# A change to a kernel

A Trainium2 kernel in Tile. Each change is traced through the code before it is run; then its result is given, and at the end why.

## The inputs

The reference program's inputs, by name, type and shape:

~~~text
L0_attn_x: float32 [4, 512, 128]
L0_attn_in_proj_w: float32 [512, 128]
L0_attn_in_proj_b: float32 [512]
L0_attn_conv_w: float32 [256, 1, 4]
L0_attn_conv_b: float32 [256]
L0_attn_dt_w: float32 [256, 256]
L0_attn_dt_b: float32 [256]
L0_attn_A_log: float32 [256, 16]
L0_attn_B_w: float32 [16, 256]
L0_attn_B_b: float32 [16]
L0_attn_C_w: float32 [16, 256]
L0_attn_C_b: float32 [16]
L0_attn_D: float32 [256]
L0_attn_out_w: float32 [128, 256]
L0_attn_out_b: float32 [128]
L0_ffn_gate_w: float32 [128, 8]
L0_ffn_gate_b: float32 [8]
L0_ffn_w1: float32 [8, 128, 512]
L0_ffn_b1: float32 [8, 512]
L0_ffn_w2: float32 [8, 512, 128]
L0_ffn_b2: float32 [8, 128]
L1_attn_w_qkv: float32 [128, 384]
L1_attn_w_proj: float32 [128, 128]
L1_attn_b_proj: float32 [128]
L1_attn_ln_gamma: float32 [128]
L1_attn_ln_beta: float32 [128]
L1_ffn_gate_w: float32 [8, 128]
L1_ffn_w1: float32 [8, 128, 704]
L1_ffn_w2: float32 [8, 704, 128]
L1_ffn_w3: float32 [8, 128, 704]
L2_attn_w_in: float32 [384, 128]
L2_attn_w_out: float32 [128, 128]
L2_attn_ln_gamma: float32 [128]
L2_attn_ln_beta: float32 [128]
L2_ffn_gate_w: float32 [128, 8]
L2_ffn_w1: float32 [8, 128, 64]
L2_ffn_b1: float32 [8, 64]
L2_ffn_w2: float32 [8, 64, 128]
L2_ffn_b2: float32 [8, 128]
L3_attn_qkv_w: float32 [384, 128]
L3_attn_qkv_b: float32 [384]
L3_attn_out_w: float32 [128, 128]
L3_attn_out_b: float32 [128]
L3_ffn_Wg: float32 [128, 16]
L3_ffn_W1: float32 [16, 128, 256]
L3_ffn_b1: float32 [16, 256]
L3_ffn_W2: float32 [16, 256, 128]
L3_ffn_b2: float32 [16, 128]
~~~

## The kernel

This version passes the check below. Parts that the changes do not touch are left out, as marked.

~~~python
import math
from contextlib import ExitStack, contextmanager
import concourse.bass as bass
import concourse.tile as tile
import ml_dtypes
import numpy as np
from concourse import mybir
from concourse._compat import with_exitstack
F32 = mybir.dt.float32
BF16 = mybir.dt.bfloat16
I32 = mybir.dt.int32
AF = mybir.ActivationFunctionType
ALU = mybir.AluOpType
AX = mybir.AxisListType
PSUM = bass.MemoryType.PSUM
DRAM = bass.MemoryType.DRAM
P = 128
B, L, D = 4, 512, 128
N = B * L
NC = N // P
EPS = 1e-5
NEG = -1e10
H, HD = 16, 8
NG = H // 4
QSCALE = 1.0 / math.sqrt(HD)
SUM = HD
PARTS, FAR, SHIFT = 6, 6 * HD, 60
# ... lines 28 to 33 stand in the diff
SLOTS = E3 * CAP3
NSC = SLOTS // P
_COLS = {}
_at = 0
for _name, _n in (
    ("in_b", 4), ("conv_w", 2 * KCONV), ("conv_b", 2), ("dt_b", 2), ("A_log", 2 * STATE), ("D", 2),
    ("B_b", 1), ("C_b", 1), ("b1_0", E0 * 4), ("b1_2", E2 // 2), ("b1_3", E3 * 2), ("b2_3", E3), ("q_b", 1), ("k_b", 1),
):
    _COLS[_name] = (_at, _n)
    _at += _n
NCOLS = _at
_ROWS = {n: i for i, n in enumerate(("out_b0", "b_proj1", "gamma1", "beta1", "gamma2", "beta2", "v_b3", "out_b3", "gate_b0"))}
_CST = {}
_at = 0
for _name, _n in (
    ("ident", P), ("rot", P), ("tri", P), ("tri8", 64), ("tri4", 16),
    ("iota", E3), ("ysel", P),
):
# ... lines 52 to 57 stand in the diff
    def put(name, v):
        at, n = _CST[name]
        c[:, at : at + n] = v
    i = np.arange(P)
    put("ident", np.eye(P))
    rot = np.zeros((P, P))
    for d in range(0, P, 2):
        rot[d + 1, d] = -1.0
        rot[d, d + 1] = 1.0
    put("rot", rot)
    put("tri", i[None, :] < i[:, None])
    for name, e in (("tri8", 8), ("tri4", 4)):
        k = np.arange(e)
# ... lines 71 to 76 stand in the diff
    kb = np.zeros((P, L), f)
    qb = np.zeros((P, NG, 2, L), f)
    pos = np.arange(L)
    for j in range(2):
        kb[64 * j + SHIFT : 64 * j + SHIFT + 3] = 1.0
        for b in range(L // P):
            r = 64 * j + FAR + 3 * b
            inside = pos // P == b
            kb[r] = inside
# ... lines 86 to 88 left out
            for g in range(NG):
                for m in range(2):
                    slope = 0.5 ** (4 * g + 2 * m + j)
                    qb[r, g, m] = sign * slope * (pos // P - b) * P
                    qb[r + 1, g, m] = sign * slope * (pos % P)
                    qb[r + 2, g, m] = -sign * slope
    dist = -np.abs(i[:, None] - i[None, :])
    diag = dist[:, None, :] * (0.5 ** np.arange(H))[None, :, None]
    mask = np.where(i[None, :] <= i[:, None], 0.0, NEG)
    b = np.concatenate([np.eye(P)[:, None], mask[:, None], diag], axis=1).astype(ml_dtypes.bfloat16)
    sel2 = np.zeros((PARTS, E2, E2, FF2), f)
# ... lines 100 to 106 stand in the diff
    out = {"x": a["L0_attn_x"].reshape(N, D)}
    def t(x):
        return np.ascontiguousarray(x)
    def chunked(x, n):
        return t(x.reshape(n, P, -1).transpose(1, 0, 2))
    cols = np.zeros((P, NCOLS), f)
    def put(name, v):
        at, n = _COLS[name]
        cols[: v.shape[0], at : at + n] = v.reshape(v.shape[0], n)
# ... lines 116 to 133 left out
    rows = np.zeros((len(_ROWS), D), f)
# ... lines 135 to 145 left out
    bc = np.concatenate([np.repeat(a["L0_attn_B_w"], 8, axis=0), np.repeat(a["L0_attn_C_w"], 8, axis=0)])
    out["m_bc"] = chunked(bc.T, 2)
    out["m_out"] = chunked(a["L0_attn_out_w"].T, 2)
    def attn(i, q, k, v, o):
        out[f"a{i}_qk"] = t(np.stack([q.reshape(D, D).T, k.reshape(D, D).T], axis=1))
        out[f"a{i}_vo"] = t(np.stack([v, o], axis=1))
    w = a["L1_attn_w_qkv"].T.reshape(3, H, HD, D)
    attn(1, w[0], w[1], w[2].reshape(D, D).T, a["L1_attn_w_proj"])
    w = a["L2_attn_w_in"].reshape(3, H, HD, D)
    attn(2, w[0], w[1], w[2].reshape(D, D).T, a["L2_attn_w_out"].T)
# ... lines 156 to 162 stand in the diff
def kernel_body(ctx: ExitStack, tc: tile.TileContext, ap: dict):
    nc = tc.nc
    act, dve, pool, pe = nc.scalar, nc.vector, nc.gpsimd, nc.tensor
    cpool = ctx.enter_context(tc.tile_pool(name="const", bufs=1))
    keep = ctx.enter_context(tc.tile_pool(name="keep", bufs=1))
    small = ctx.enter_context(tc.tile_pool(name="small", bufs=2))
    dram = ctx.enter_context(tc.tile_pool(name="dram", bufs=1, space=DRAM))
# ... lines 170 to 172 left out
    def bank(tag="bank"):
        tag = tag if psum["split"] else "bank"
        return psum["one"].tile([P, 512], F32, tag=tag, name=tag, bufs=psum["bufs"].get(tag, 2))
    @contextmanager
    def banks(name, wides, split=False, **bufs):
        with ExitStack() as st:
            if wides:
                psum["wide"] = st.enter_context(tc.tile_pool(name=f"{name}w", bufs=wides, space=PSUM))
            psum["one"] = st.enter_context(tc.tile_pool(name=f"{name}o", bufs=2, space=PSUM))
# ... lines 182 to 191 left out
    rows = cpool.tile([P, len(_ROWS), D], F32, name="rows")
# ... lines 193 to 198 left out
    eps = cpool.tile([P, 1], F32, name="eps")
    dve.memset(eps, EPS)
    def const(name):
        at, n = _CST[name]
        return cst[:, at : at + n]
    def col(name, i=0):
        at, _ = _COLS[name]
        return cols[:, at + i : at + i + 1]
    def row(name, n=4):
# ... lines 208 to 213 stand in the diff
    nc.sync.dma_start(out=pick2, in_=ap["c_pick2"])
    def norm_stats(src):
        st = small.tile([P, NC, 6], F32, tag="ln_st", name="ln_st")
        mv = small.tile([P, NC, 2], F32, tag="ln_mv", name="ln_mv")
        for c in range(NC):
            dve.bn_stats(out=st[:, c, :], in_=src[:, c, :])
            dve.bn_aggr(out=mv[:, c, :], in_=st[:, c, :])
        ve = small.tile([P, NC], F32, tag="ln_ve", name="ln_ve")
        dve.tensor_scalar(ve, mv[:, :, 1], EPS, None, ALU.add)
# ... lines 223 to 231 left out
        return mv, r
    def normalize(dst, src, stats=None, chunks=range(NC)):
        mv, r = stats or norm_stats(src)
        for c in chunks:
            dve.tensor_scalar(dst[:, c, :], src[:, c, :], mv[:, c, 0:1], r[:, c : c + 1], ALU.subtract, ALU.mult)
    def transpose_chunks(dst, src, n, first=0):
        for q in range(first // 4, n // 4):
            pt = bank("py" if q % 2 and n == NC else "bank")
# ... lines 240 to 245 stand in the diff
        transpose_chunks(xnT, s, NC)
        return xnT
    def end_layer(i, s, y):
        act.activation(y, y, AF.Silu)
        half = NC // 2
        out = ap["out"].rearrange("(c p) d -> p c d", p=P) if i == 3 else None
        for h in range(2):
            cs = slice(h * half, (h + 1) * half)
            dve.tensor_tensor(s[:, cs, :], s[:, cs, :], y[:, cs, :], ALU.mult)
            dve.tensor_tensor(x[:, cs, :], x[:, cs, :], s[:, cs, :], ALU.add)
            if i == 3:
                nc.sync.dma_start(out=out[:, cs, :], in_=x[:, cs, :])
    def gate_logits(at, e, xnT):
        pg = bank()
# ... lines 260 to 273 stand in the diff
    def over_sum(dst, v, e, of=None):
        sm = small.tile([P, NC], F32, tag="g_sm", name="g_sm")
        dve.tensor_reduce(sm, v if of is None else of, AX.X, ALU.add)
        dve.reciprocal(sm, sm)
        dve.tensor_tensor(dst, v, bc(sm, e), ALU.mult)
    def top2(v, e, scratch):
        sh = [P, NC, e, e]
        other = v[:, :, None, :].to_broadcast(sh)
        own = v[:, :, :, None].to_broadcast(sh)
        gt, eq = scratch(sh), scratch(sh)
        dve.tensor_tensor(gt, other, own, ALU.is_gt)
        dve.tensor_tensor(eq, other, own, ALU.is_equal)
        tri = const(f"tri{e}").rearrange("p (a b) -> p a b", b=e)[:, None, :, :].to_broadcast(sh)
        dve.tensor_tensor(eq, eq, tri, ALU.mult)
        dve.tensor_tensor(gt, gt, eq, ALU.add)
        sel = small.tile([P, NC, e], F32, tag="t2_sel", name="t2_sel")
        dve.tensor_reduce(sel, gt, AX.X, ALU.add)
        dve.tensor_scalar(sel, sel, 2.0, None, ALU.is_lt)
        return sel
    def weighted_bias(acc, cw, b2, e):
        for q in range(NC // 4):
# ... lines 295 to 301 stand in the diff
                pe.matmul(pa[:, i * P : (i + 1) * P], cwT[:, i * P : (i + 1) * P], b2, start=True, stop=True)
            act.copy(acc[:, 4 * q : 4 * q + 4, :], pa.rearrange("p (c d) -> p c d", d=D))
    def add_weighted(acc, py, cw, tb, e, first=False):
        for i in range(4):
            c = 4 * tb + i
            src = py[:, i * P : (i + 1) * P]
            if first:
                dve.tensor_scalar(acc[:, c, :], src, cw[:, c, e : e + 1], None, ALU.mult)
            else:
                dve.scalar_tensor_tensor(acc[:, c, :], src, cw[:, c, e : e + 1], acc[:, c, :], ALU.mult, ALU.add)
    def moe0_gate(xnT, scratch):
        lg, pv = gate_logits(0, E0, xnT)
# ... lines 314 to 316 left out
        sel = top2(lg, E0, scratch)
        ex = exp_shifted(lg, E0)
        dve.tensor_tensor(ex, ex, sel, ALU.mult)
        cw = small.tile([P, NC, E0], F32, tag="cw", name="cw")
        over_sum(cw, ex, E0)
        yield cw
    class Experts:
        def __init__(self, fp, xnT, cw, acc):
            self.fp, self.xnT, self.cw, self.acc = fp, xnT, cw, acc
            self.steps = [(e, tb) for e in range(E0) for tb in range(4)]
            self.w, self.h = {}, {}
        def load(self, e):
            if e < E0 and e not in self.w:
                w1 = self.fp.tile([P, FF0], F32, tag="w1", name="w1")
                nc.sync.dma_start(out=w1, in_=ap["f0_w1"][e])
                w2 = self.fp.tile([P, 4, D], F32, tag="w2", name="w2")
                nc.sync.dma_start(out=w2, in_=ap["f0_w2"][e].rearrange("(f p) d -> p f d", p=P))
                self.w[e] = (w1, w2)
# ... lines 335 to 345 left out
        def output(self, k):
            e, tb = self.steps[k]
            h, w2 = self.h.pop(k), self.w[e][1]
            py = bank("py")
            for i in range(4):
                cs = slice(i * P, (i + 1) * P)
                for f in range(4):
                    pe.matmul(py[:, cs], h[:, f, cs], w2[:, f, :], start=(f == 0), stop=(f == 3))
            return lambda: add_weighted(self.acc, py, self.cw, tb, e)
    def layer0(ctx0, mp, fp, s_out, acc):
# ... lines 356 to 370 left out
        xnT = keep.tile([P, N], F32, name="xnT")
        at, n = _COLS["A_log"]
# ... lines 373 to 415 left out
            w1 = mp.tile([P, L], F32, tag="w1", name="w1")
# ... lines 417 to 440 left out
        st = [{} for _ in tiles]
        last = len(tiles)
# ... lines 443 to 459 left out
                dve.tensor_tensor(dBx, batch[tiles[n][0]]["B"], st[n][1], ALU.mult)
# ... lines 461 to 480 left out
        def back(b):
            po = bank()
            for i in range(4):
                cs = slice(i * P, (i + 1) * P)
                for o in range(2):
                    pe.matmul(po[:, cs], batch[b][f"yz{o}"][:, cs], w_out[:, o, :], start=(o == 0), stop=(o == 1))
            return lambda: dve.tensor_tensor(
                s_out[:, 4 * b : 4 * b + 4, :], po.rearrange("p (c d) -> p c d", d=D), row("out_b0"), ALU.add
            )
# ... lines 490 to 504 left out
        engines = {mybir.EngineType.PE, mybir.EngineType.Activation, mybir.EngineType.DVE, mybir.EngineType.Pool}
        with tc.manual_schedule(engines=engines | {mybir.EngineType.SP}):
# ... lines 507 to 527 left out
            for n in range(LEAD + AHEAD):
                fetch(n, 0, AHEAD)
                if n == LEAD - 1:
                    cw = next(gate)
# ... lines 532 to 535 left out
            ex = Experts(fp, xnT, cw, acc)
            ex.load(0)
            drive(0)
            for n in range(last):
# ... lines 540 to 553 left out
                if n % 8 == 1:
                    experts(n // 4)
                    if r == 9 and b + 1 < B:
                        after(0, silus, b + 1)
                    after(0, exp_ln)
                if r == 10 and b:
# ... lines 560 to 565 stand in the diff
                if n % 4 == 3 and n > 3:
                    sum_states(n // 4 - 1)
                while later.get(n):
                    fn, args = later[n].pop(0)
                    fn(*args)
            sum_states(last // 4 - 1)
            while any(later.values()):
                now += 1
                while later.get(now):
# ... lines 575 to 581 stand in the diff
        nc.sync.dma_start(out=wvo, in_=ap[f"a{i}_vo"])
        causal = i == 1
        kinds = ("q", "k")
        if i == 2:
            kinds = ("q", "k", "qr", "kr")
            rope = lp.tile([P, 2, L], F32, name="rope")
            nc.sync.dma_start(out=rope, in_=ap["c_rope"])
# ... lines 589 to 596 left out
        last = len(groups)
        st = [{} for _ in groups]
        outs = {}
        def pair(lhs, rhs, n, m, blk, lo, hi, rows, own):
            ps = wide()
            cs = slice(blk * P, (blk + 1) * P)
# ... lines 603 to 610 left out
        def values(b):
            vt = vaug[b % 2]
            pv = bank()
            for c in range(4):
                cs = slice(b * L + c * P, b * L + (c + 1) * P)
# ... lines 616 to 623 left out
        def split(t, d, b):
# ... lines 625 to 627 left out
            tt(t, t, d[:, :, 0, :], ALU.subtract)
            yield
            cp(d[:, :, 1, :], t)
            tt(d[:, 0, 2, :], t[:, 0, :], d[:, 0, 1, :], ALU.subtract)
            tt(d[:, 1, 3, :], t[:, 1, :], d[:, 1, 1, :], ALU.subtract)
            cp(d[:, 0, 3:5, :], d[:, 0, 0:1, :].to_broadcast([P, 2, L]))
            cp(d[:, 1, 2:6:3, :], d[:, 1, 0:1, :].to_broadcast([P, 2, L]))
            yield
            cp(d[:, 0, 5, :], d[:, 0, 1, :])
# ... lines 637 to 642 stand in the diff
                pe.matmul(w[:, m, :], wqk[:, m, :], xnT[:, ts], start=True, stop=True)
            t = lp.tile([P, 2, L], F32, tag="qk", name="qk")
            if i == 3:
                act.activation(t[:, 0, :], w[:, 0, :], AF.Identity, bias=qbs, scale=QSCALE)
                act.activation(t[:, 1, :], w[:, 1, :], AF.Identity, bias=col("k_b"))
            else:
                act.activation(t[:, 0, :], w[:, 0, :], AF.Identity, scale=QSCALE)
                act.copy(t[:, 1, :], w[:, 1, :])
# ... lines 651 to 654 left out
            if i == 2:
# ... lines 656 to 664 left out
                parts.append((r, lp.tile([P, 2, PARTS, L], BF16, tag="rparts", name="rparts")))
# ... lines 666 to 708 left out
            rows = lp.tile([12, L], BF16, tag="rows", name="rows", bufs=2)
# ... lines 710 to 720 left out
                s[kc] = lp.tile([P, 4, L], F32, tag="at", name="at", bufs=3)
# ... lines 722 to 743 left out
        def finish(n):
# ... lines 745 to 749 left out
            pt = bank()
# ... lines 751 to 765 left out
            o = outs.pop(b)
            oT = lp.tile([P, L], F32, tag="oT", name="oT")
            transpose_chunks(oT, o, 4)
            yield 1
            pp = bank()
            for c in range(4):
                pe.matmul(pp[:, c * P : (c + 1) * P], oT[:, c * P : (c + 1) * P], wvo[:, 1, :], start=True, stop=True)
            ppv = pp.rearrange("p (c d) -> p c d", d=D)
            sb = s_io[:, 4 * b : 4 * b + 4, :]
# ... lines 775 to 780 stand in the diff
            engines |= {mybir.EngineType.Pool, mybir.EngineType.SP}
        ahead, lead = {1: (8, 12), 2: (0, 8), 3: (7, 11)}[i]
        jobs = []
        free, went = [None], [False]
        def aside():
            free[0] = next(beside, None)
        def slot(k, second=False):
            bank_left = True
            for job in sorted(jobs, key=lambda j: j[0]):
                if job[0] <= k and bank_left:
                    got = next(job[1], None)
                    if got is None:
                        jobs.remove(job)
# ... lines 794 to 799 stand in the diff
                i == 2 or not second or not was
            ):
                aside()
                went[0] = True
        def begins(k):
            n, r = divmod(k + lead, 4)
            if r == 0 and n < last and (n % NG or n == 0):
                spread(n)
            if r == 2 and n < last and n % NG == 0 and n:
# ... lines 809 to 811 left out
        def step(k):
            begins(k)
            f = k + ahead
            for m in range(2):
                if f < 4 * last:
                    first_pass(f // 4, f % 4, m)
                if m == 1 and k > 0:
                    apply((k - 1) // 4, (k - 1) % 4)
                    if k % 4 == 0:
                        jobs.append([k + 1, finish(k // 4 - 1)])
                if k >= 0:
                    probabilities(k // 4, k % 4, m)
                if m == 0:
                    slot(k)
            if i != 2 and f % 4 == 3 and f < 4 * last:
                stages = shift(f // 4)
                next(stages)
# ... lines 829 to 834 stand in the diff
            for k in range(-lead, -ahead):
                begins(k)
            for k in range(-ahead, 4 * last):
                step(k)
            apply(last - 1, 3)
            jobs.append([k, finish(last - 1)])
            while jobs:
                k += 1
                slot(k)
            for _ in beside:
                pass
    def post_norm(i, s):
        normalize(s, s)
        for q in range(4):
# ... lines 849 to 892 stand in the diff
        w2 = fp.tile([P, E2 // 2, D], F32, name="w2")
        nc.sync.dma_start(out=w2, in_=ap["f2_w2"].rearrange("(g e) h d -> (e h) g d", e=2))
        b2 = fp.tile([PARTS * E2, D], BF16, name="b2")
        left = fp.tile([PARTS * E2, D], F32, name="left")
        for k in range(PARTS):
            nc.sync.dma_start(out=left[k * E2 : (k + 1) * E2, :], in_=ap["f2_b2"])
        yield
        part = fp.tile([PARTS * E2, D], BF16, name="part")
        dve.memset(b2, 0.0)
        for k in range(3):
            dve.tensor_copy(part, left)
# ... lines 904 to 909 stand in the diff
        ex = exp_shifted(lg, E2)
        yield
        over_sum(ex, ex, E2)
        yield
        both = fp.tile([P, 2, NC, E2, E2], F32, tag="h", name="t2")
        halves = [both[:, k] for k in range(2)]
        sel = top2(ex, E2, lambda sh: halves.pop())
        yield
        dve.tensor_tensor(ex, ex, sel, ALU.mult)
        tw = small.tile([P, NC], F32, tag="tw", name="tw")
        dve.tensor_reduce(tw, ex, AX.X, ALU.add)
        cw = small.tile([P, NC, E2], F32, tag="cw", name="cw")
# ... lines 922 to 930 left out
        for tb in range(4):
            ts = slice(tb * L, (tb + 1) * L)
            pt = psum["one"].tile([P, 2 * L], BF16, tag="bank", name="bank", bufs=psum["bufs"]["bank"])
            rows = PARTS * E2
            for i in range(4):
                pe.transpose(
                    pt[:rows, i * P : (i + 1) * P], cw6[:, 4 * tb + i].rearrange("p s e -> p (s e)"), ident_bf
                )
            cwT = fp.tile([rows, L], BF16, tag="cwT", name="cwT")
            dve.tensor_copy(cwT, pt[:rows, :L])
            yield
            h = fp.tile([P, E2 // 2, L], F32, tag="h", name="h")
            phs = [wide() for _ in range(2)]
            for g in range(E2 // 2):
                wg = w1[:, 2 * g : 2 * g + 2, :].rearrange("p e h -> p (e h)")
# ... lines 946 to 952 stand in the diff
                pe.matmul(pw, sel2[:, g, :], cwT, start=True, stop=True)
                dve.tensor_tensor(h[:, g, :], h[:, g, :], pw, ALU.mult)
                if g % 2:
                    yield
            for i in range(4):
                cs = slice(i * P, (i + 1) * P)
                py = bank()
                pe.matmul(py[:, :D], cwT[:, cs], b2, start=True, stop=False)
                for g in range(E2 // 2):
                    pe.matmul(py[:, :D], h[:, g, cs], w2[:, g, :], start=False, stop=g == E2 // 2 - 1)
                dve.tensor_copy(acc[:, 4 * tb + i, :], py[:, :D])
                yield
# ... lines 965 to 972 stand in the diff
        lg, pv = gate_logits(E0 + E1 + E2, E3, xnT)
        act.copy(lg, pv)
        ex = exp_shifted(lg, E3)
        over_sum(ex, ex, E3)
        ve = rp.tile([P, 2, NC], F32, name="ve")
        dve.tensor_reduce(ve[:, 0, :], ex, AX.X, ALU.max)
        dve.tensor_tensor(ex, ex, bc(ve[:, 0, :], E3), ALU.is_equal)
        dve.tensor_tensor(ex, ex, const("iota")[:, None, :].to_broadcast([P, NC, E3]), ALU.mult)
        dve.tensor_reduce(ve[:, 1, :], ex, AX.X, ALU.min)
        dve.tensor_scalar(ve[:, 1, :], ve[:, 1, :], float(E3), None, ALU.add)
        pt = bank()
# ... lines 984 to 994 left out
        for _ in range(4):
            yield "free"
        yield
        rk = rp.tile([P, NC, 3], F32, name="rk")
# ... lines 999 to 1038 left out
        def load(e):
            if e < E3:
                w1 = rp.tile([P, FF3], F32, tag="w1", name="w1", bufs=2)
                nc.sync.dma_start(out=w1, in_=ap["f3_w1"][e])
                w2 = rp.tile([P, 2, D], F32, tag="w2", name="w2", bufs=3)
                nc.sync.dma_start(out=w2, in_=ap["f3_w2"][e].rearrange("(f p) d -> p f d", p=P))
                w[e] = (w1, w2)
        load(0)
        for _ in range(4):
# ... lines 1048 to 1075 left out
            xb = rp.tile([P, 2, CAP3], F32, tag="xb", name="xb", bufs=3)
# ... lines 1077 to 1089 left out
        def output(e):
            xb, _ = hid.pop(e)
            py = bank()
            for f in range(2):
                pe.matmul(py[:, :CAP3], w[e][1][:, f, :], xb[:, f, :], start=(f == 0), stop=(f == 1))
            dve.tensor_scalar(oT[:, e * CAP3 : (e + 1) * CAP3], py[:, :CAP3], 0.5, col("b2_3", e), ALU.mult, ALU.add)
# ... lines 1096 to 1112 left out
        for c in range(NC):
            pool.indirect_dma_start(
                out=y[:, c, :], out_offset=None, in_=obuf[:, :], in_offset=at_slot(c),
                bounds_check=SLOTS - 1, oob_is_err=False,
            )
    s = keep.tile([P, NC, D], F32, name="s")
    acc = keep.tile([P, NC, D], F32, name="acc")
    with banks("l0", 0, True, bank=3, py=1, dBx=2, B=1, y=1):
        with tc.tile_pool(name="moe0", bufs=2) as fp, tc.tile_pool(name="mamba", bufs=1) as mp:
# ... lines 1122 to 1124 left out
    with banks("l1", 3, True, bank=1, py=1), tc.tile_pool(name="heads", bufs=1) as hp:
        vaug = [hp.tile([P, 4, H, 32], F32, name=f"vaug{n}") for n in range(2)]
        def blocks(p, kind):
            return [[p.tile([P, L], BF16, name=f"{kind}{g}{m}") for m in range(2)] for g in range(NG)]
        pads = {k: blocks(hp, k) for k in ("q", "k")}
        for t in (*vaug, *(t for g in pads["q"] for t in g)):
            pool.memset(t, 0.0)
        for g in pads["k"]:
            for t in g:
                nc.sync.dma_start(out=t, in_=ap["c_kb"])
        def sum_column(v):
            for t in vaug:
# ... lines 1137 to 1153 stand in the diff
        xnT = begin_layer(s)
        with tc.tile_pool(name="attn3", bufs=1) as lp, tc.tile_pool(name="moe3", bufs=1) as rp:
            attention(3, lp, xnT, pads, vaug, s, moe3(rp, s, xnT, acc))
        end_layer(3, s, acc)
def kernel(**inputs):
    import concourse.bacc as bacc
    from concourse.bass_utils import run_bass_kernel_spmd
    arrays = _layout({k: np.asarray(v) for k, v in inputs.items()}) | _constants()
# ... lines 1162 to 1172 left out
~~~

## The check

Each version is built for the chip and then run in the instruction-level simulator with its race detector on. The run must end, and the outputs must be finite and agree with the reference within bounds. A version can fail by a data race, a semaphore race, a deadlock, NaN or inf, wrong values, a read of memory that it has not written, or a refusal by the build. The simulator fills memory that was never written with NaN and refuses most reads of bytes that still belong to an earlier tile. Tile gives a tile its slot at its first write; tiles of one tag take their slots in the order in which the code first writes them, while other ready work may be reordered; a deadlock over slots is found when the kernel is built.

## Change 1, to the kernel above

~~~diff
--- before.py
+++ after.py
@@ -28,6 +28,9 @@
 INNER, STATE, KCONV = 256, 16, 4
 E0, FF0 = 8, 512
 E1, FF1 = 4, 704
+NF1 = (FF1 + P - 1) // P
+SLOT1 = 256
+TILES1 = (2 * N - E1) // SLOT1 + E1
 E2, FF2 = 8, 64
 E3, FF3 = 16, 256
 CAP3 = math.ceil(1.25 * N / E3)
@@ -52,6 +55,12 @@
     _CST[_name] = (_at, _n)
     _at += _n
 NCST = _at
+_RT = {}
+_at = 0
+for _name, _n in (("before", P), ("ones", P), ("tile", TILES1), ("full", N // SLOT1), ("carry", E1 * NC)):
+    _RT[_name] = (_at, _n)
+    _at += _n
+NRT = _at
 def _constants():
     f = np.float32
     c = np.zeros((P, NCST), f)
@@ -71,6 +80,13 @@
         put(name, (k[None, :] < k[:, None]).reshape(1, -1))
     put("iota", np.arange(E3)[None, :] - E3)
     put("ysel", (np.arange(32)[None, None, :] == 8 * np.arange(4)[None, :, None] + i[:, None, None] % 8).reshape(P, P))
+    route = np.zeros((P, NRT), f)
+    for name, v in (
+        ("before", i[:, None] < i[None, :]), ("ones", 1.0), ("tile", np.arange(TILES1)),
+        ("full", SLOT1 * np.arange(N // SLOT1)), ("carry", np.tile(np.arange(NC) > 0, E1)),
+    ):
+        at, n = _RT[name]
+        route[:, at : at + n] = v
     th = np.repeat(f(1000.0) ** (f(-2.0) * np.arange(1, HD // 2 + 1, dtype=f) / f(HD)), 2).astype(f)
     args = np.arange(1, L + 1, dtype=f)[:, None] * th[None, :]
     rope = np.stack([np.tile(fn(args.astype(np.float64)).T, (H, 1)) for fn in (np.cos, np.sin)], axis=1).astype(f)
@@ -100,7 +116,7 @@
     sel2[:3] = np.eye(E2)[None, :, :, None]
     pick2 = np.repeat(np.eye(3, dtype=f)[[0, 1, 0, 2, 1, 0]], E2, axis=0)
     bf = ml_dtypes.bfloat16
-    return {"c_main": c, "c_rope": rope, "c_kb": kb.astype(bf), "c_qb": qb.astype(bf), "c_own": b, "c_pick2": pick2,
+    return {"c_main": c, "c_rope": rope, "c_kb": kb.astype(bf), "c_qb": qb.astype(bf), "c_own": b, "c_pick2": pick2, "c_route": route,
             "c_sel2": sel2.reshape(PARTS * E2, E2 // 2, P).astype(bf)}
 def _layout(a):
     f = np.float32
@@ -156,7 +172,11 @@
     attn(3, qkv3[:, 0], qkv3[:, 1], qkv3[:, 2].reshape(D, D).T, a["L3_attn_out_w"].T)
     for i, w1, w2 in ((0, "w1", "w2"), (1, "w1", "w2"), (2, "w1", "w2"), (3, "W1", "W2")):
         out[f"f{i}_w1"], out[f"f{i}_w2"] = a[f"L{i}_ffn_{w1}"], a[f"L{i}_ffn_{w2}"]
-    out["f1_w3"] = a["L1_ffn_w3"]
+    pad = NF1 * P - FF1
+    w1, w3 = (np.pad(out.pop("f1_w1") if n == "w1" else a["L1_ffn_w3"], ((0, 0), (0, 0), (0, pad))) for n in ("w1", "w3"))
+    w2 = np.pad(out.pop("f1_w2"), ((0, 0), (0, pad), (0, 0))).reshape(-1, NF1, P, D).transpose(0, 2, 1, 3)
+    w13 = np.stack([w.reshape(-1, D, NF1, P) for w in (w1, w3)], axis=3)
+    out["f1_w"] = t(np.concatenate([w13.reshape(-1, D, 2 * NF1 * P), w2.reshape(-1, P, NF1 * D)], axis=2).reshape(-1, 3 * NF1 * P))
     out["f0_b2"], out["f2_b2"] = a["L0_ffn_b2"], a["L2_ffn_b2"]
     return out
 @with_exitstack
@@ -208,6 +228,9 @@
         r = _ROWS[name]
         return rows[:, r : r + 1, :].to_broadcast([P, n, D])
     ident = const("ident")
+    zero = cpool.tile([P, D], F32, name="zero")
+    pool.memset(zero, 0.0)
+    xs1 = dram.tile([TILES1 * SLOT1, D], F32, name="xs1")
     sel2 = cpool.tile([PARTS * E2, E2 // 2, P], BF16, name="sel2")
     nc.sync.dma_start(out=sel2, in_=ap["c_sel2"])
     pick2 = cpool.tile([PARTS * E2, 3], F32, name="pick2")
@@ -240,6 +263,47 @@
             for i in range(4):
                 pe.transpose(pt[:, i * P : (i + 1) * P], src[:, 4 * q + i, :], ident)
             (act.copy if q % 2 else dve.tensor_copy)(dst[:, q * 512 : (q + 1) * 512], pt)
+    table = [None]
+    def use_exp():
+        if table[0] != "exp":
+            act.preload_act_table_set("natural_log_exp_and_others")
+            table[0] = "exp"
+    class Work:
+        def __init__(self):
+            self.queue = []
+        def add(self, key, stages):
+            self.queue.append((key, stages))
+        def step(self):
+            while self.queue:
+                got = next(self.queue[0][1], None)
+                if got is not None:
+                    return got
+                self.queue.pop(0)
+        def need(self, key):
+            while any(k == key for k, _ in self.queue):
+                self.step()
+    work = Work()
+    def rows_norm(dst, src):
+        st = small.tile([P, 4, 6], F32, tag="r_st", name="r_st")
+        mv = small.tile([P, 4, 2], F32, tag="r_mv", name="r_mv")
+        for c in range(4):
+            dve.bn_stats(out=st[:, c, :], in_=src[:, c, :])
+            dve.bn_aggr(out=mv[:, c, :], in_=st[:, c, :])
+        ve = small.tile([P, 4], F32, tag="r_ve", name="r_ve")
+        dve.tensor_scalar(ve, mv[:, :, 1], EPS, None, ALU.add)
+        r = small.tile([P, 4], F32, tag="r_r", name="r_r")
+        use_exp()
+        act.activation(r, ve, AF.Ln)
+        act.activation(r, r, AF.Exp, scale=-0.5)
+        yield 0
+        t = small.tile([P, 4], F32, tag="r_t", name="r_t")
+        dve.tensor_tensor(t, r, r, ALU.mult)
+        dve.tensor_tensor(t, t, ve, ALU.mult)
+        dve.tensor_scalar(t, t, -0.5, 1.5, ALU.mult, ALU.add)
+        dve.tensor_tensor(r, r, t, ALU.mult)
+        for c in range(4):
+            dve.tensor_scalar(dst[:, c, :], src[:, c, :], mv[:, c, 0:1], r[:, c : c + 1], ALU.subtract, ALU.mult)
+        yield 0
     def begin_layer(s):
         normalize(s, x)
         xnT = keep.tile([P, N], F32, name="xnT")
@@ -260,14 +324,14 @@
         pv = pg[:, : NC * e].rearrange("p (c e) -> p c e", e=e)
         for c in range(NC):
             pe.matmul(pv[:, c, :], xnT[:, c * P : (c + 1) * P], gates[:, at : at + e], start=True, stop=True)
-        lg = small.tile([P, NC, e], F32, tag=f"lg{e}", name=f"lg{e}")
+        lg = small.tile([P, NC, e], F32, tag=f"lg{e}", name=f"lg{e}", bufs=1)
         return lg, pv
     def bc(v, e):
         return v[:, :, None].to_broadcast([P, NC, e])
     def exp_shifted(lg, e):
         mx = small.tile([P, NC], F32, tag="g_mx", name="g_mx")
         dve.tensor_reduce(mx, lg, AX.X, ALU.max)
-        ex = small.tile([P, NC, e], F32, tag=f"g_ex{e}", name=f"g_ex{e}")
+        ex = small.tile([P, NC, e], F32, tag=f"g_ex{e}", name=f"g_ex{e}", bufs=1)
         dve.tensor_tensor(ex, lg, bc(mx, e), ALU.subtract)
         act.activation(ex, ex, AF.Exp)
         return ex
@@ -295,7 +359,7 @@
             pt = bank()
             for i in range(4):
                 pe.transpose(pt[:e, i * P : (i + 1) * P], cw[:, 4 * q + i, :], ident)
-            cwT = small.tile([e, 512], F32, tag="cwT", name="cwT")
+            cwT = small.tile([e, 512], F32, tag="cwT", name="cwT", bufs=1)
             act.copy(cwT, pt[:e, :])
             pa = bank()
             for i in range(4):
@@ -560,6 +624,11 @@
                     after(0, lambda b: after(3, back(b)), b - 1)
                 fetch(n + LEAD + AHEAD, 0, AHEAD)
                 fetch(n + AHEAD, 1, AHEAD + 1)
+                if 0 <= n - 40 < TILES1:
+                    nc.sync.dma_start(
+                        out=xs1[(n - 40) * SLOT1 : (n - 39) * SLOT1, :].rearrange("(h p) d -> p h d", p=P),
+                        in_=zero[:, None, :].to_broadcast([P, 2, D]),
+                    )
                 decay(n + LEAD + 1)
                 drive(n + 1)
                 scan(n)
@@ -575,7 +644,7 @@
                     fn, args = later[now].pop(0)
                     fn(*args)
             back(B - 1)()
-    def attention(i, lp, xnT, pads, vaug, s_io, beside=iter(())):
+    def attention(i, lp, xnT, pads, vaug, s_io, beside=iter(()), done=lambda b: None):
         wqk = lp.tile([P, 2, P], F32, name="wqk")
         nc.sync.dma_start(out=wqk, in_=ap[f"a{i}_qk"])
         wvo = lp.tile([P, 2, D], F32, name="wvo")
@@ -637,6 +706,7 @@
             cp(d[:, 1, 4, :], d[:, 1, 1, :])
             yield
         def project(b):
+            work.need((i - 1, b))
             ts = slice(b * L, (b + 1) * L)
             w = wide()
             for m in range(2):
@@ -775,6 +845,7 @@
             dve.tensor_tensor(sb, ppv, row("out_b3") if i == 3 else sb, ALU.add)
             if i == 1:
                 pool.tensor_tensor(sb, sb, row("b_proj1"), ALU.add)
+            done(b)
             yield 1
         engines = {mybir.EngineType.PE, mybir.EngineType.Activation, mybir.EngineType.DVE}
         if i == 3:
@@ -794,6 +865,8 @@
                     else:
                         job[0] = k + 1
                         bank_left = not got
+            if bank_left and work.step() is not None:
+                return
             was = went[0]
             went[0] = False
             if free[0] == "free" or free[0] == "dve" and not second or free[0] is None and bank_left and (
@@ -829,6 +902,8 @@
                 jobs.append([k + 2, stages])
             slot(k, True)
         with tc.manual_schedule(engines=engines):
+            table[0] = None
+            use_exp()
             for _ in project(0):
                 pass
             aside()
@@ -849,44 +924,212 @@
             cs = slice(4 * q, 4 * q + 4)
             dve.tensor_tensor(s[:, cs, :], s[:, cs, :], row(f"gamma{i}"), ALU.mult)
             pool.tensor_tensor(s[:, cs, :], s[:, cs, :], row(f"beta{i}"), ALU.add)
-    def moe1(fp, xnT, acc):
-        nf = (FF1 + P - 1) // P
-        lg, pv = gate_logits(E0, E1, xnT)
-        act.copy(lg, pv)
-        ex = exp_shifted(lg, E1)
-        over_sum(ex, ex, E1)
-        sel = top2(ex, E1, lambda sh: fp.tile(sh, F32, tag="t2", name="t2"))
-        dve.tensor_tensor(ex, ex, sel, ALU.mult)
-        cw = small.tile([P, NC, E1], F32, tag="cw", name="cw")
-        over_sum(cw, ex, E1)
-        whole = FF1 // P
-        for e in range(E1):
-            w1 = fp.tile([P, FF1], F32, tag="w1", name="w1")
-            nc.sync.dma_start(out=w1, in_=ap["f1_w1"][e])
-            w3 = fp.tile([P, FF1], F32, tag="w3", name="w3")
-            nc.sync.dma_start(out=w3, in_=ap["f1_w3"][e])
-            w2 = fp.tile([P, nf, D], F32, tag="w2", name="w2")
+    def post_rows(i, s, b):
+        sb = s[:, 4 * b : 4 * b + 4, :]
+        yield from rows_norm(sb, sb)
+        dve.tensor_tensor(sb, sb, row(f"gamma{i}"), ALU.mult)
+        pool.tensor_tensor(sb, sb, row(f"beta{i}"), ALU.add)
+        yield 0
+    class Routed:
+        def __init__(self, rp, wp, s, xnT, rows):
+            self.rp, self.wp, self.s, self.xnT, self.rows = rp, wp, s, xnT, rows
+            self.xs = xs1
+            self.ys = dram.tile([TILES1 * SLOT1, D], F32, name="ys1")
+            self.w, self.x, self.h = {}, {}, {}
+        def at(self, a, c):
+            return bass.IndirectOffsetOnAxis(ap=self.pos[:, a, c : c + 1], axis=0)
+        def route(self):
+            rp, wp = self.rp, self.wp
+            tab = wp.tile([P, NRT], F32, name="route")
+            nc.sync.dma_start(out=tab, in_=ap["c_route"])
+            def table_of(name):
+                at, n = _RT[name]
+                return tab[:, at : at + n]
+            lg, pv = gate_logits(E0, E1, self.xnT)
+            act.copy(lg, pv)
+            for q in range(4):
+                cs = slice(4 * q, 4 * q + 4)
+                pool.tensor_copy(self.rows[:, cs, :], self.s[:, cs, :])
+            yield "dve"
+            ex = exp_shifted(lg, E1)
+            yield "dve"
+            over_sum(ex, ex, E1)
+            yield "dve"
+            sel = top2(ex, E1, lambda sh: wp.tile(sh, F32, tag="t2", name="t2", bufs=2))
+            yield "dve"
+            dve.tensor_tensor(ex, ex, sel, ALU.mult)
+            cw = small.tile([P, NC, E1], F32, tag="cw", name="cw")
+            over_sum(cw, ex, E1)
+            yield "dve"
+            sv = wp.tile([P, E1 * NC], F32, name="sv")
+            dve.tensor_copy(sv.rearrange("p (e c) -> p e c", e=E1), sel.rearrange("p c e -> p e c"))
+            upto = wp.tile([P, E1 * NC], F32, name="upto")
+            dve.tensor_tensor_scan(upto, table_of("carry"), sv, 0.0, ALU.mult, ALU.add)
+            prev = wp.tile([P, E1 * NC], F32, name="prev")
+            dve.tensor_tensor(prev, upto, sv, ALU.subtract)
+            yield
+            pr = bank()
+            n = E1 * NC
+            pe.matmul(pr[:, :n], table_of("before"), sv, start=True, stop=False)
+            pe.matmul(pr[:, :n], table_of("ones"), prev, start=False, stop=True)
+            last = upto.rearrange("p (e c) -> p e c", e=E1)[:, :, NC - 1]
+            pe.matmul(pr[:, n : n + E1], table_of("ones"), last, start=True, stop=True)
+            rk = wp.tile([P, n + E1], F32, name="rk")
+            dve.tensor_copy(rk, pr[:, : n + E1])
+            yield "dve"
+            nt = N // SLOT1
+            more = wp.tile([P, E1, nt], F32, name="more")
+            dve.tensor_tensor(
+                more, rk[:, n:, None].to_broadcast([P, E1, nt]),
+                table_of("full")[:, None, :].to_broadcast([P, E1, nt]), ALU.is_gt,
+            )
+            tl = wp.tile([P, E1], F32, name="tl")
+            dve.tensor_reduce(tl, more, AX.X, ALU.add)
+            end = wp.tile([P, E1], F32, name="end")
+            dve.tensor_tensor_scan(end, table_of("ones")[:, :E1], tl, 0.0, ALU.mult, ALU.add)
+            base = wp.tile([P, E1], F32, name="base")
+            dve.tensor_tensor(base, end, tl, ALU.subtract)
+            dve.tensor_scalar(base, base, float(SLOT1), 1.0, ALU.mult, ALU.add)
+            yield "dve"
+            pl = wp.tile([P, NC, E1], F32, name="pl")
+            dve.tensor_tensor(
+                pl, rk[:, :n].rearrange("p (e c) -> p c e", e=E1), base[:, None, :].to_broadcast([P, NC, E1]), ALU.add
+            )
+            dve.tensor_tensor(pl, pl, sel, ALU.mult)
+            two = wp.tile([P, 2, NC], F32, name="two")
+            dve.tensor_reduce(two[:, 1, :], pl, AX.X, ALU.max)
+            dve.tensor_reduce(two[:, 0, :], pl, AX.X, ALU.add)
+            dve.tensor_tensor(two[:, 0, :], two[:, 0, :], two[:, 1, :], ALU.subtract)
+            dve.tensor_tensor(pl, pl, bc(two[:, 1, :], E1), ALU.is_equal)
+            dve.tensor_scalar(two, two, -1.0, None, ALU.add)
+            self.pos = rp.tile([P, 2, NC], I32, name="pos")
+            dve.tensor_copy(self.pos, two)
+            yield "dve"
+            self.cw2 = rp.tile([P, 2, NC], F32, name="cw2")
+            dve.tensor_tensor(pl, pl, cw, ALU.mult)
+            dve.tensor_reduce(self.cw2[:, 1, :], pl, AX.X, ALU.add)
+            dve.tensor_tensor(pl, cw, pl, ALU.subtract)
+            dve.tensor_reduce(self.cw2[:, 0, :], pl, AX.X, ALU.add)
+            over = wp.tile([P, TILES1, E1], F32, name="over")
+            dve.tensor_tensor(
+                over, table_of("tile")[:, :, None].to_broadcast([P, TILES1, E1]),
+                end[:, None, :].to_broadcast([P, TILES1, E1]), ALU.is_ge,
+            )
+            et = wp.tile([P, TILES1], F32, name="et")
+            dve.tensor_reduce(et, over, AX.X, ALU.add)
+            dve.tensor_scalar(et, et, float(E1 - 1), None, ALU.min)
+            self.expert = rp.tile([P, TILES1], I32, name="expert")
+            dve.tensor_copy(self.expert, et)
+            yield "free"
+            for c in range(NC):
+                for a in range(2):
+                    pool.indirect_dma_start(
+                        out=self.xs[:, :], out_offset=self.at(a, c), in_=self.rows[:, c, :], in_offset=None,
+                        bounds_check=TILES1 * SLOT1 - 1, oob_is_err=False,
+                    )
+                    yield "free"
+                    yield "free"
+            for k in range(2):
+                self.load(k)
+                yield "free"
+        def load(self, k):
+            if k < TILES1:
+                e = nc.values_load(
+                    self.expert[0:1, k : k + 1], engines=[mybir.EngineType.SP], min_val=0, max_val=E1 - 1,
+                    skip_runtime_bounds_check_because="a count of at most E1, then the smaller of it and E1 - 1",
+                )
+                self.w[k] = self.wp.tile([P, 3, NF1 * P], F32, tag="w", name="w", bufs=3)
+                nc.sync.dma_start(out=self.w[k].rearrange("p a f -> p (a f)"), in_=ap["f1_w"][bass.ds(e * P, P), :])
+                self.x[k] = self.wp.tile([P, 2, D], F32, tag="xr", name="xr", bufs=3)
+                nc.sync.dma_start(
+                    out=self.x[k], in_=self.xs[k * SLOT1 : (k + 1) * SLOT1, :].rearrange("(h p) d -> p h d", p=P)
+                )
+        def turned(self, k):
+            pt = bank()
+            for h in range(2):
+                pe.transpose(pt[:, h * P : (h + 1) * P], self.x[k][:, h, :], ident)
+            self.x[k] = self.fp.tile([P, SLOT1], F32, tag="xT", name="xT", bufs=2)
+            dve.tensor_copy(self.x[k], pt[:, :SLOT1])
+        def output(self, k):
+            h, w = self.h.pop(k), self.w.pop(k)[:, 2, :]
+            py = bank("py")
+            for i in range(2):
+                cs = slice(i * P, (i + 1) * P)
+                for f in range(NF1):
+                    pe.matmul(py[:, cs], h[:, f, cs], w[:, f * P : (f + 1) * P], start=(f == 0), stop=(f == NF1 - 1))
+            yt = self.fp.tile([P, 2 * D], F32, tag="yt", name="yt", bufs=2)
+            act.copy(yt, py[:, : 2 * D])
             nc.sync.dma_start(
-                out=w2[:, :whole, :], in_=ap["f1_w2"][e, : whole * P, :].rearrange("(f p) d -> p f d", p=P)
+                out=self.ys[k * SLOT1 : (k + 1) * SLOT1, :].rearrange("(h p) d -> p h d", p=P),
+                in_=yt.rearrange("p (h d) -> p h d", d=D),
             )
-            nc.sync.dma_start(out=w2[: FF1 - whole * P, whole, :], in_=ap["f1_w2"][e, whole * P :, :])
-            for tb in range(4):
-                ts = slice(tb * 512, (tb + 1) * 512)
-                h = fp.tile([P, nf, 512], F32, tag="h", name="h", bufs=2)
-                for f in range(nf):
-                    n = min(P, FF1 - f * P)
+        def run(self, fp):
+            self.fp = fp
+            w13 = lambda k: self.w[k][:, :2, :].rearrange("p a f -> p (a f)").rearrange("p (f m j) -> p f m j", m=2, j=P)
+            self.load(2)
+            self.turned(0)
+            for k in range(TILES1):
+                h = self.h[k] = fp.tile([P, NF1, SLOT1], F32, tag="h", name="h", bufs=2)
+                wk = w13(k)
+                for f in range(0, NF1, 2):
                     ph = wide()
-                    for m, w in enumerate((w1, w3)):
-                        pe.matmul(ph[:n, m, :], w[:, f * P : f * P + n], xnT[:, ts], start=True, stop=True)
-                    act.activation(h[:n, f, :], ph[:n, 0, :], AF.Silu)
-                    dve.tensor_tensor(h[:n, f, :], h[:n, f, :], ph[:n, 1, :], ALU.mult)
-                py = bank("py" if tb % 2 else "bank")
-                for i in range(4):
-                    cs = slice(i * P, (i + 1) * P)
-                    for f in range(nf):
-                        n = min(P, FF1 - f * P)
-                        pe.matmul(py[:, cs], h[:n, f, cs], w2[:n, f, :], start=(f == 0), stop=(f == nf - 1))
-                add_weighted(acc, py, cw, tb, e, first=(e == 0))
+                    for g in range(2):
+                        for m in range(2):
+                            pe.matmul(
+                                ph[:, g, m * SLOT1 : (m + 1) * SLOT1], wk[:, f + g, m, :], self.x[k], start=True, stop=True
+                            )
+                    act.activation(h[:, f : f + 2, :], ph[:, :, :SLOT1], AF.Silu)
+                    dve.tensor_tensor(h[:, f : f + 2, :], h[:, f : f + 2, :], ph[:, :, SLOT1:], ALU.mult)
+                    if f == 0 and k:
+                        self.output(k - 1)
+                        self.load(k + 2)
+                    if f == 2 and k + 1 < TILES1:
+                        self.turned(k + 1)
+                    work.step()
+                table[0] = "silu"
+            self.output(TILES1 - 1)
+        def back(self, b, y, xnT):
+            yg = self.rp.tile([P, 4, D], F32, tag="yg", name="yg", bufs=2)
+            y = y[:, 4 * b : 4 * b + 4, :]
+            for c in range(4):
+                for a, to in enumerate((y, yg)):
+                    pool.indirect_dma_start(
+                        out=to[:, c, :], out_offset=None, in_=self.ys[:, :], in_offset=self.at(a, 4 * b + c),
+                        bounds_check=TILES1 * SLOT1 - 1, oob_is_err=False,
+                    )
+            yield 0
+            yield 0
+            yield 0
+            for c in range(4):
+                w = [self.cw2[:, a, 4 * b + c : 4 * b + c + 1] for a in range(2)]
+                dve.tensor_scalar(y[:, c, :], y[:, c, :], w[0], None, ALU.mult)
+                dve.scalar_tensor_tensor(y[:, c, :], yg[:, c, :], w[1], y[:, c, :], ALU.mult, ALU.add)
+            yield 0
+            yield from turn(b, self.s, y, yg, xnT)
+    def turn(b, s, yb, e, xnT):
+        cs = slice(4 * b, 4 * b + 4)
+        sb, xb = s[:, cs, :], x[:, cs, :]
+        if table[0] == "silu":
+            act.activation(yb, yb, AF.Silu)
+            yield 0
+        else:
+            use_exp()
+            act.activation(e, yb, AF.Exp, scale=-1.0)
+            yield 0
+            dve.tensor_scalar(e, e, 1.0, 3e38, ALU.add, ALU.min)
+            dve.reciprocal(e, e)
+            yield 0
+            pool.tensor_tensor(yb, yb, e, ALU.mult)
+            yield 0
+        dve.tensor_tensor(sb, sb, yb, ALU.mult)
+        dve.tensor_tensor(xb, xb, sb, ALU.add)
+        yield 0
+        yield from rows_norm(sb, xb)
+        pt = bank()
+        for c in range(4):
+            pe.transpose(pt[:, c * P : (c + 1) * P], sb[:, c, :], ident)
+        act.copy(xnT[:, b * L : (b + 1) * L], pt)
+        yield 1
     def moe2(fp, xnT, acc):
         w1 = fp.tile([P, E2, FF2], F32, name="w1")
         nc.sync.dma_start(out=w1, in_=ap["f2_w1"].rearrange("e d h -> d e h"))
@@ -904,6 +1147,8 @@
             dve.scalar_tensor_tensor(b2, part, pick2[:, k : k + 1], b2, ALU.mult, ALU.add)
             dve.tensor_tensor(left, left, part, ALU.subtract)
         yield
+        for b in range(B):
+            work.need((1, b))
         lg, pv = gate_logits(E0 + E1, E2, xnT)
         act.copy(lg, pv)
         yield
@@ -946,7 +1191,8 @@
                 pe.matmul(phs[g // 2][:, g % 2, :], wg, xnT[:, ts], start=True, stop=True)
             for g in range(E2 // 2):
                 act.activation(h[:, g, :], phs[g // 2][:, g % 2, :], AF.Gelu, bias=col("b1_2", g))
-            act.preload_act_table_set("natural_log_exp_and_others")
+            table[0] = None
+            use_exp()
             yield
             for g in range(E2 // 2):
                 pw = bank()
@@ -965,8 +1211,6 @@
     def moe3(rp, xn, xnT, y):
         xbuf = dram.tile([SLOTS, D], F32, name="xbuf")
         obuf = dram.tile([SLOTS, D], F32, name="obuf")
-        zero = rp.tile([P, D], F32, name="zero")
-        pool.memset(zero, 0.0)
         nc.sync.dma_start(
             out=xbuf.rearrange("(c p) d -> p c d", p=P), in_=zero[:, None, :].to_broadcast([P, NSC, D])
         )
@@ -1137,17 +1381,23 @@
                 pool.memset(t[:, :, :, SUM : SUM + 1], v)
         sum_column(1.0)
         xnT = begin_layer(s)
-        with tc.tile_pool(name="attn1", bufs=1) as lp:
-            attention(1, lp, xnT, pads, vaug, s)
-        post_norm(1, s)
-        with tc.tile_pool(name="moe1", bufs=2) as fp:
-            moe1(fp, xnT, acc)
-        end_layer(1, s, acc)
-        sum_column(0.0)
-        xnT = begin_layer(s)
-        with tc.tile_pool(name="attn2", bufs=1) as lp, tc.tile_pool(name="moe2", bufs=1) as fp:
-            pads.update({k: blocks(lp, k) for k in ("qr", "kr")})
-            attention(2, lp, xnT, pads, vaug, s, moe2(fp, xnT, acc))
+        with tc.tile_pool(name="route1", bufs=1) as rp:
+            with tc.tile_pool(name="moe1w", bufs=1) as wp:
+                routed = Routed(rp, wp, s, xnT, acc)
+                with tc.tile_pool(name="attn1", bufs=1) as lp:
+                    attention(1, lp, xnT, pads, vaug, s, routed.route(), lambda b: work.add((0, b), post_rows(1, s, b)))
+                with tc.tile_pool(name="moe1", bufs=1) as fp, tc.manual_schedule(
+                    engines={mybir.EngineType.PE, mybir.EngineType.Activation, mybir.EngineType.DVE, mybir.EngineType.SP}
+                ):
+                    routed.run(fp)
+                    xnT = keep.tile([P, N], F32, name="xnT")
+                    for b in range(B):
+                        work.add((1, b), routed.back(b, acc, xnT))
+                    work.need((1, 0))
+            sum_column(0.0)
+            with tc.tile_pool(name="attn2", bufs=1) as lp, tc.tile_pool(name="moe2", bufs=1) as fp:
+                pads.update({k: blocks(lp, k) for k in ("qr", "kr")})
+                attention(2, lp, xnT, pads, vaug, s, moe2(fp, xnT, acc))
         post_norm(2, s)
         end_layer(2, s, acc)
         sum_column(1.0)
~~~

### Trace

1. Hunks in order.
- Constants: NF1 = 6, SLOT1 = 256, TILES1 = 4092 // 256 + 4 = 19. A `c_route` table of 128 + 128 + 19 + 8 + 64 = 347 columns is added.
- `_layout`: w1, w3 and w2 are padded to 768 and packed as `f1_w` [1024, 2304].
- Setup: `zero` moves to `cpool`, and DRAM `xs1` [4864, 128] is added.
- Helpers: `use_exp`, `Work` and `rows_norm` (four `small` tiles kept across yields).
- `small` tags lg, g_ex and cwT go to bufs=1.
- Layer 0: zero stores into `xs1` on SP.
- `attention`: `done`, `work.need`, a `work.step` in `slot`, and `use_exp` at the start.
- `moe1` becomes `Routed`; `turn` replaces `end_layer(1)` and the second `begin_layer`.
- `moe2`: waits for (1, b). `moe3`: uses the outer `zero`.
- Driver: pools `route1`, `moe1w` and `moe1`, and a new `xnT`.

2. Packed weights. `w13` stacks to (E, D, 6, 2, 128), and the device view is `"p (f m j) -> p f m j", m=2`, the same order over 1536 columns. w2 becomes (E, 128, 6, 128), and `w[:, f * P : (f + 1) * P]` takes block f with the hidden index on partitions. `bass.ds(e * P, P)` for e = 3 ends at 512, within the 1024 rows. Padded hidden columns give silu(0) * 0 = 0 against zero rows of w2. The layout agrees.

3. Can a rank be wrong? `sv` is laid out as e * 16 + c. The scan with `carry` 0 at c = 0 and 1 elsewhere restarts for each expert, so `upto` is inclusive over chunks and `prev` exclusive. The `before` matmul sums partitions i < j; the `ones` matmul adds all partitions of earlier chunks. That is the exclusive rank by token. The totals go to columns 64..67 of the same bank with `start=True`. By the PSUM page of the Trainium skill this clears only the bits, and the first group has finished, so its data stay.

4. Do 19 tiles suffice? `more` compares a total with 0, 256, .., 1792 and counts ceil(total / 256), 8 at most for 2048. Four counts summing to 4096 need at most 19 tiles. `base` is 256 * start + 1, so every chosen value of `pl` is at least 1 and unchosen ones are 0. The max gives one place and the sum less the max the other; subtracting 1 gives places 0..4863. The two differ, so `is_equal` marks one expert. The weights are `pl * cw` and the remainder. Places are unique within each scatter, which the DMA page requires. `over` counts ends at or below the tile number, capped at 3, so an unused tile 18 reads expert 3 and zero rows.

5. Are all rows of `xs1` written before `load` reads them? The layer 0 stores run for n = 40..58 and cover 19 blocks if `last` exceeds 58. The tiles list is left out, but `n // 4` drives 32 expert steps at `n % 8 == 1`, which suggests 128 tiles. The scatters follow, then reads through the same tile; Tile records these accesses. `ys` gets 256 rows from each `output(k)`, k = 0..18, including `self.output(TILES1 - 1)`. The gathers come after all of them.

6. Does the scatter send the right input? The old experts read the pre-attention `xnT`. `pool.tensor_copy(self.rows[:, cs, :], self.s[:, cs, :])` is emitted by the first `aside()`, right after `project(0)` and before any `finish` is queued. It therefore takes the pre-attention s. The next to rewrite `acc` is `back`, after the scatters in program order.

7. Slots in `run`. Loads 0 and 1 come from `route`, load 2 at the start. At k = 1, f = 0: `output(0)` pops w[0], then `load(3)` takes its slot; xr slot 0 was released by `turned(0)`. At k = 9: `output(8)`, `load(11)` over w[8]. At k = 18: `output(17)`, and `load(20)` does nothing. `wk` is taken before its entry is popped. h has two slots: h[k+1] needs `output(k-1)`, issued in trip k. xT[k+1] is written while xT[k] is read, with two slots. On SP the store of `yt` precedes the load, and that store waits only on work already issued. No cycle forms.

8. PSUM. Banks: 3 * 2 + 1 + 1 = 8. Each `ph` holds w1 and w3 halves of 256 columns for two f values, one bank per f. ACT reads the first halves across both banks; DVE reads the second halves after ACT through h. `turned`, the `pr` stage and `turn` each fill and empty the single `bank` within one stage, so nothing keeps it across a yield. No Pool operand is in PSUM.

9. Could work run late? `done(b)` queues `post_rows` after the `b_proj1` add. Leftovers are stepped in `run`, and first-in-first-out order puts them ahead of (1, 0). `work.need((1, 0))` sits inside the manual block. In attention 2, `project(b)` calls `need((1, b))`, and `moe2` needs all four before `gate_logits`. Whether `values(b)` follows `project(b)` is in left-out lines. `back` uses `self.rp`, `pos`, `cw2` and `ys`, all outliving `moe1w`; the closed `wp` and `fp` are not touched by it.

10. New `xnT` in the one-slot `keep` pool: its first write is in `turn(0)`, and the old one's last readers are attention 1 and the gate, all emitted earlier. The residual s for batch b is normalised from x in `rows_norm(sb, xb)`, matching `normalize(s, x)`. The `small` tiles of `rows_norm` stay alive across one yield, but `Work` advances only its head, so two slots do.

11. Activation tables. `table[0]` is a hint. In the first trip of `run` it still says "exp" after a Silu, so Ln may follow without a preload. The ScalarE page says the compiler back end places a load before an activation that needs one, so only time is lost. The sigmoid branch clamps 1 + exp(-y) at 3e38 before the reciprocal; inf would need y below about -88.

12. bufs=1 for lg, g_ex and cwT: each lg and g_ex tag is used once per expert count in a layer. In `weighted_bias`, cwT is copied, consumed by four matmuls, then rewritten, in order. No wait runs backwards.

13. Space: `wp` takes 27648 for w, 3072 for xr, 2048 for t2 and about 4 KiB more. It stands beside attn1, which lacks attn2's 16 KiB of qr and kr blocks, the rope tile and the moe2 tiles. `rp` adds about 4.5 KiB beside attn2. The full total cannot be formed from the printed lines.

14. `values_load` on SP reads `expert[0:1, k : k + 1]`, an I32 tile written in `route`, with bounds 0..3. In attention 1 SP is outside the manual set, so the register read and its DMA are left to Tile. The Trainium skill does not say more.

15. Weighing. No fault follows from the printed lines. The riskiest new access is the runtime-indexed weight load beside reads of scattered `xs1`; it is closed by the clamp `float(E1 - 1)`, the zero stores and the 19-tile bound. What remains open is SBUF space and the register path. The forecast is a pass.

Verdict before the run: it passes the check (chance of passing: 77 in 100).

### Result

The version passed the check.

## Why change 1 passed

A near version produced NaN or inf:

~~~text
NonfiniteError: xs1_3602 has 32000 nan elements, 97.65625%
~~~

From that version to this one:

~~~diff
--- before.py
+++ after.py
@@ -229,4 +229,7 @@
         return rows[:, r : r + 1, :].to_broadcast([P, n, D])
     ident = const("ident")
+    zero = cpool.tile([P, D], F32, name="zero")
+    pool.memset(zero, 0.0)
+    xs1 = dram.tile([TILES1 * SLOT1, D], F32, name="xs1")
     sel2 = cpool.tile([PARTS * E2, E2 // 2, P], BF16, name="sel2")
     nc.sync.dma_start(out=sel2, in_=ap["c_sel2"])
@@ -622,4 +625,9 @@
                 fetch(n + LEAD + AHEAD, 0, AHEAD)
                 fetch(n + AHEAD, 1, AHEAD + 1)
+                if 0 <= n - 40 < TILES1:
+                    nc.sync.dma_start(
+                        out=xs1[(n - 40) * SLOT1 : (n - 39) * SLOT1, :].rearrange("(h p) d -> p h d", p=P),
+                        in_=zero[:, None, :].to_broadcast([P, 2, D]),
+                    )
                 decay(n + LEAD + 1)
                 drive(n + 1)
@@ -926,5 +934,5 @@
         def __init__(self, rp, wp, s, xnT, rows):
             self.rp, self.wp, self.s, self.xnT, self.rows = rp, wp, s, xnT, rows
-            self.xs = dram.tile([TILES1 * SLOT1, D], F32, name="xs1")
+            self.xs = xs1
             self.ys = dram.tile([TILES1 * SLOT1, D], F32, name="ys1")
             self.w, self.x, self.h = {}, {}, {}
@@ -1204,6 +1212,4 @@
         xbuf = dram.tile([SLOTS, D], F32, name="xbuf")
         obuf = dram.tile([SLOTS, D], F32, name="obuf")
-        zero = rp.tile([P, D], F32, name="zero")
-        pool.memset(zero, 0.0)
         nc.sync.dma_start(
             out=xbuf.rearrange("(c p) d -> p c d", p=P), in_=zero[:, None, :].to_broadcast([P, NSC, D])
~~~

The riskiest place is the read of scattered `xs1`. The 2 * 2048 = 4096 scattered rows cannot fill 19 * 256 = 4864, so at least 768 rows receive no token. Yet `load(k)` reads all 256 rows of every tile.

The line that keeps this right is the layer 0 store with `in_=zero[:, None, :].to_broadcast([P, 2, D])` under `if 0 <= n - 40 < TILES1:`. It covers all 19 blocks before any scatter. `self.xs = xs1` makes the scatters and loads use that same tensor, so Tile orders them after the zeros. `zero` now sits in `cpool` with its `pool.memset`.

The near version made its own `xs1` inside `Routed` and stored no zeros. Its message gives 32000 NaN elements as 97.65625%, so the access held 32768 = 256 * 128 elements, the size of one `load`. 768 elements were finite: likely 6 token rows, with 250 rows never written. The message names the tensor but not the instruction; the `load` DMA is the likely reader.

The deciding rule is the check's own: never-written memory is NaN. Places stay unique and in range through the rank scan, `base` and the 19-tile bound.

The trace in hindsight. The forecast was right. Step 5 decided it, with step 4: zero stores over 19 blocks, then scatters, then whole-tile reads through one tensor. The near version's message confirms that padding rows are really read.

One detail of step 1 is false: `rows_norm` makes five `small` tiles and keeps three of them, `mv`, `ve` and `r`, across its yield; `st` is last read before it and `t` is made after it. Step 14 speaks only of loads 0 and 1; loads 2 to 18 are issued in `run`, whose manual set includes SP. Recounted: 347 table columns, 19 tiles, 4864 rows, 27648 bytes for `w`, 8 banks.

Step 5 rested on a guess of 128 scan tiles, since the list is left out; the pass shows that the blocks read were written. Step 9 left the order of `values(b)` open and step 13 the SBUF total; the pass settles both for the checker. It also settles step 14's register load there. Nothing here was run on a chip.

To carry over. When a change scatters rows into padded tiles and then reads whole tiles, count rows read against rows scattered. Find the store that fills the rest of that same tensor before the scatter, over every block.
